# Per-batch Q, K and V projection of the attention layer rescheduled into a V-first, four-unit pipeline with wider SBUF buffers

A Trainium2 kernel in raw Bass, reviewed for correctness before it was run.

## The reference

~~~python
import numpy as np
import jax
import jax.numpy as jnp
def _softmax(x, axis=-1):
    return jax.nn.softmax(x, axis=axis)
def _gelu(x):
    return jax.nn.gelu(x, approximate=True)
def _silu(x):
    return jax.nn.silu(x)
def _sigmoid(x):
    return jax.nn.sigmoid(x)
def _layernorm(x, axis=-1, eps=1e-05):
    m = jnp.mean(x, axis=axis, keepdims=True)
    v = jnp.var(x, axis=axis, keepdims=True)
    return (x - m) / jnp.sqrt(v + eps)
def _scatter_add(tgt, idx, src, axis=0):
    return tgt.at[idx].add(src)
def _segment_sum(src, seg, n):
    return jax.ops.segment_sum(src, seg, n)
kernel_name = 'mk_recurrent_d2_jaxref_r4_5d888d'
def setup_inputs(seed: int=0):
    np.random.seed(seed)
    _w = jnp.asarray
    def _L0_attn_setup():
        import jax, jax.numpy as jnp
        import numpy as np
        DT_MIN, DT_MAX, STAB_EPS, RMS_EPS = (0.0001, 10.0, 1e-08, 1e-06)
        def soft_clamp(x, mn=DT_MIN, mx=DT_MAX):
            center = (mx + mn) / 2.0
            half = (mx - mn) / 2.0
            return center + half * jnp.tanh((x - center) / half)
        key = jax.random.key(seed)
        ks = jax.random.split(key, 8)
        B, L, D, N = (1, 1024, 256, 16)
        s = D ** (-0.5)
        x = jax.random.normal(ks[0], (B, L, D), jnp.float32)
        A_log = jnp.broadcast_to(jnp.log(jnp.arange(1, N + 1, dtype=jnp.float32)), (D, N))
        W_delta = jax.random.normal(ks[1], (D, D), jnp.float32) * s
        b_delta = jax.random.normal(ks[2], (D,), jnp.float32) * 0.1
        W_B = jax.random.normal(ks[3], (D, N), jnp.float32) * s
        W_C = jax.random.normal(ks[4], (D, N), jnp.float32) * s
        D_skip = jax.random.normal(ks[5], (D,), jnp.float32) * 0.1 + 1.0
        norm_weight = jnp.ones((D,), jnp.float32)
        return {'x': x, 'A_log': A_log, 'W_delta': W_delta, 'b_delta': b_delta, 'W_B': W_B, 'W_C': W_C, 'D_skip': D_skip, 'norm_weight': norm_weight}
    _L0_attn_in = _L0_attn_setup()
    def _L0_ffn_setup():
        import jax, jax.numpy as jnp
        import numpy as np
        D_MODEL = 256
        EXPERT_DIM = 128
        N_EXPERTS = 8
        TOP_K = 2
        def _sq_relu(h):
            return jnp.square(jax.nn.relu(h))
        key = jax.random.key(seed)
        ks = jax.random.split(key, 6)
        s = 0.02
        x = jax.random.normal(ks[0], (2, 512, D_MODEL), dtype=jnp.float32)
        Ws1 = jax.random.normal(ks[1], (D_MODEL, EXPERT_DIM), dtype=jnp.float32) * s
        Ws2 = jax.random.normal(ks[2], (EXPERT_DIM, D_MODEL), dtype=jnp.float32) * s
        W1 = jax.random.normal(ks[3], (N_EXPERTS, D_MODEL, EXPERT_DIM), dtype=jnp.float32) * s
        W2 = jax.random.normal(ks[4], (N_EXPERTS, EXPERT_DIM, D_MODEL), dtype=jnp.float32) * s
        Wr = jax.random.normal(ks[5], (D_MODEL, N_EXPERTS), dtype=jnp.float32) * s
        return {'x': x, 'Ws1': Ws1, 'Ws2': Ws2, 'W1': W1, 'W2': W2, 'Wr': Wr}
    _L0_ffn_in = _L0_ffn_setup()
    def _L1_attn_setup():
        import jax, jax.numpy as jnp
        import numpy as np
        EMBED_DIM = 256
        NUM_HEADS = 16
        EFF_HEADS = NUM_HEADS // 2
        HEAD_DIM = EMBED_DIM // NUM_HEADS
        LAMBDA_INIT = 0.8
        B, N = (2, 512)
        key = jax.random.key(seed)
        ks = jax.random.split(key, 14)
        s = 0.02
        return {'x': jax.random.normal(ks[0], (B, N, EMBED_DIM), dtype=jnp.float32), 'Wq': jax.random.normal(ks[1], (EMBED_DIM, EMBED_DIM), dtype=jnp.float32) * s, 'bq': jnp.zeros((EMBED_DIM,), dtype=jnp.float32), 'Wk': jax.random.normal(ks[2], (EMBED_DIM, EMBED_DIM), dtype=jnp.float32) * s, 'bk': jnp.zeros((EMBED_DIM,), dtype=jnp.float32), 'Wv': jax.random.normal(ks[3], (EMBED_DIM, EMBED_DIM), dtype=jnp.float32) * s, 'bv': jnp.zeros((EMBED_DIM,), dtype=jnp.float32), 'Wp': jax.random.normal(ks[4], (EMBED_DIM, EMBED_DIM), dtype=jnp.float32) * s, 'bp': jnp.zeros((EMBED_DIM,), dtype=jnp.float32), 'lambda_q1': jax.random.normal(ks[5], (EFF_HEADS, 1, HEAD_DIM), dtype=jnp.float32) * s, 'lambda_k1': jax.random.normal(ks[6], (EFF_HEADS, 1, HEAD_DIM), dtype=jnp.float32) * s, 'lambda_q2': jax.random.normal(ks[7], (EFF_HEADS, 1, HEAD_DIM), dtype=jnp.float32) * s, 'lambda_k2': jax.random.normal(ks[8], (EFF_HEADS, 1, HEAD_DIM), dtype=jnp.float32) * s}
    _L1_attn_in = _L1_attn_setup()
    def _L1_ffn_setup():
        import jax, jax.numpy as jnp
        import numpy as np
        B, C, D = (2, 512, 256)
        I = 512
        E, K = (8, 2)
        CF = 1.25
        key = jax.random.key(seed)
        k1, k2, k3, k4 = jax.random.split(key, 4)
        scale = 0.02
        return {'hidden_states': jax.random.normal(k1, (B, C, D), jnp.float32), 'Wg': jax.random.normal(k2, (E, D), jnp.float32) * scale, 'W1': jax.random.normal(k3, (E, D, 2 * I), jnp.float32) * scale, 'W2': jax.random.normal(k4, (E, I, D), jnp.float32) * scale}
    _L1_ffn_in = _L1_ffn_setup()
    _d = {'L0_attn_x': _L0_attn_in['x'], 'L0_attn_A_log': _L0_attn_in['A_log'], 'L0_attn_W_delta': _L0_attn_in['W_delta'], 'L0_attn_b_delta': _L0_attn_in['b_delta'], 'L0_attn_W_B': _L0_attn_in['W_B'], 'L0_attn_W_C': _L0_attn_in['W_C'], 'L0_attn_D_skip': _L0_attn_in['D_skip'], 'L0_attn_norm_weight': _L0_attn_in['norm_weight'], 'L0_ffn_Ws1': _L0_ffn_in['Ws1'], 'L0_ffn_Ws2': _L0_ffn_in['Ws2'], 'L0_ffn_W1': _L0_ffn_in['W1'], 'L0_ffn_W2': _L0_ffn_in['W2'], 'L0_ffn_Wr': _L0_ffn_in['Wr'], 'L1_attn_Wq': _L1_attn_in['Wq'], 'L1_attn_bq': _L1_attn_in['bq'], 'L1_attn_Wk': _L1_attn_in['Wk'], 'L1_attn_bk': _L1_attn_in['bk'], 'L1_attn_Wv': _L1_attn_in['Wv'], 'L1_attn_bv': _L1_attn_in['bv'], 'L1_attn_Wp': _L1_attn_in['Wp'], 'L1_attn_bp': _L1_attn_in['bp'], 'L1_attn_lambda_q1': _L1_attn_in['lambda_q1'], 'L1_attn_lambda_k1': _L1_attn_in['lambda_k1'], 'L1_attn_lambda_q2': _L1_attn_in['lambda_q2'], 'L1_attn_lambda_k2': _L1_attn_in['lambda_k2'], 'L1_ffn_Wg': _L1_ffn_in['Wg'], 'L1_ffn_W1': _L1_ffn_in['W1'], 'L1_ffn_W2': _L1_ffn_in['W2']}
    _x0 = _d['L0_attn_x']
    _d['L0_attn_x'] = jax.random.normal(jax.random.fold_in(jax.random.key(seed), 1), (4, 2048, 256), dtype=_x0.dtype)
    del _x0
    return _d
def reference(L0_attn_x, L0_attn_A_log, L0_attn_W_delta, L0_attn_b_delta, L0_attn_W_B, L0_attn_W_C, L0_attn_D_skip, L0_attn_norm_weight, L0_ffn_Ws1, L0_ffn_Ws2, L0_ffn_W1, L0_ffn_W2, L0_ffn_Wr, L1_attn_Wq, L1_attn_bq, L1_attn_Wk, L1_attn_bk, L1_attn_Wv, L1_attn_bv, L1_attn_Wp, L1_attn_bp, L1_attn_lambda_q1, L1_attn_lambda_k1, L1_attn_lambda_q2, L1_attn_lambda_k2, L1_ffn_Wg, L1_ffn_W1, L1_ffn_W2):
    def _L0_attn_ref(x, A_log, W_delta, b_delta, W_B, W_C, D_skip, norm_weight):
        import jax, jax.numpy as jnp
        import numpy as np
        DT_MIN, DT_MAX, STAB_EPS, RMS_EPS = (0.0001, 10.0, 1e-08, 1e-06)
        def soft_clamp(x, mn=DT_MIN, mx=DT_MAX):
            center = (mx + mn) / 2.0
            half = (mx - mn) / 2.0
            return center + half * jnp.tanh((x - center) / half)
        rms = jnp.sqrt(jnp.mean(x * x, axis=-1, keepdims=True) + RMS_EPS)
        xn = norm_weight * x / rms
        delta = soft_clamp(jax.nn.softplus(xn @ W_delta + b_delta))
        Bp = xn @ W_B
        C = xn @ W_C
        A = -jnp.exp(A_log)
        half_dA = 0.5 * delta[..., None] * A
        denom_inv = 1.0 / jnp.maximum(1.0 - half_dA, STAB_EPS)
        A_bar = (1.0 + half_dA) * denom_inv
        B_bar = jnp.sqrt(delta)[..., None] * Bp[:, :, None, :] * denom_inv
        Bx = B_bar * xn[..., None]
        def step(h, inp):
            a_t, bx_t, c_t = inp
            h = a_t * h + bx_t
            y_t = jnp.einsum('bdn,bn->bd', h, c_t)
            return (h, y_t)
        h0 = jnp.zeros((x.shape[0], A.shape[0], A.shape[1]), x.dtype)
        seq = (jnp.moveaxis(A_bar, 1, 0), jnp.moveaxis(Bx, 1, 0), jnp.moveaxis(C, 1, 0))
        _, ys = jax.lax.scan(step, h0, seq)
        y = jnp.moveaxis(ys, 0, 1) + D_skip * xn
        return y
    def _L0_ffn_ref(x, Ws1, Ws2, W1, W2, Wr):
        import jax, jax.numpy as jnp
        import numpy as np
        D_MODEL = 256
        EXPERT_DIM = 128
        N_EXPERTS = 8
        TOP_K = 2
        def _sq_relu(h):
            return jnp.square(jax.nn.relu(h))
        shape = x.shape
        xf = x.reshape(-1, D_MODEL)
        out_shared = _sq_relu(xf @ Ws1) @ Ws2
        logits = xf @ Wr
        top_vals, top_idx = jax.lax.top_k(logits, TOP_K)
        rw = jax.nn.softmax(top_vals.astype(jnp.float32), axis=-1).astype(x.dtype)
        onehot = jax.nn.one_hot(top_idx, N_EXPERTS, dtype=x.dtype)
        prob = jnp.einsum('tk,tke->te', rw, onehot)
        prob = jnp.trunc(prob)
        h = _sq_relu(jnp.einsum('td,edf->tef', xf, W1))
        y = jnp.einsum('tef,efd->ted', h, W2)
        out_routed = jnp.einsum('ted,te->td', y, prob)
        return (out_shared + out_routed).reshape(shape)
    def _L1_attn_ref(x, Wq, bq, Wk, bk, Wv, bv, Wp, bp, lambda_q1, lambda_k1, lambda_q2, lambda_k2):
        import jax, jax.numpy as jnp
        import numpy as np
        EMBED_DIM = 256
        NUM_HEADS = 16
        EFF_HEADS = NUM_HEADS // 2
        HEAD_DIM = EMBED_DIM // NUM_HEADS
        LAMBDA_INIT = 0.8
        B, N = (2, 512)
        Bb, Nn, C = x.shape
        H, H2, hd = (NUM_HEADS, EFF_HEADS, HEAD_DIM)
        scale = hd ** (-0.5)
        q = (x @ Wq.T + bq).reshape(Bb, Nn, H, hd).transpose(0, 2, 1, 3)
        k = (x @ Wk.T + bk).reshape(Bb, Nn, H, hd).transpose(0, 2, 1, 3)
        v = (x @ Wv.T + bv).reshape(Bb, Nn, H, hd).transpose(0, 2, 1, 3)
        q1, q2 = (q[:, :H2], q[:, H2:])
        k1, k2 = (k[:, :H2], k[:, H2:])
        v1, v2 = (v[:, :H2], v[:, H2:])
        l1 = jnp.exp(jnp.minimum((lambda_q1 * lambda_k1).sum((-1, -2)), 5.0))
        l2 = jnp.exp(jnp.minimum((lambda_q2 * lambda_k2).sum((-1, -2)), 5.0))
        lv = (l1 - l2 + LAMBDA_INIT).mean()
        a1 = jax.nn.softmax(jnp.einsum('bhnd,bhmd->bhnm', q1, k1) * scale, axis=-1)
        x1 = jnp.einsum('bhnm,bhmd->bhnd', a1, v1).transpose(0, 2, 1, 3).reshape(Bb, Nn, C // 2)
        a2 = jax.nn.softmax(jnp.einsum('bhnd,bhmd->bhnm', q2, k2) * scale, axis=-1)
        x2 = jnp.einsum('bhnm,bhmd->bhnd', a2, v2).transpose(0, 2, 1, 3).reshape(Bb, Nn, C // 2)
        out = jnp.concatenate([x1 - lv * x2, x2], axis=-1) @ Wp.T + bp
        return out
    def _L1_ffn_ref(hidden_states, Wg, W1, W2):
        import jax, jax.numpy as jnp
        import numpy as np
        B, C, D = (2, 512, 256)
        I = 512
        E, K = (8, 2)
        CF = 1.25
        Bx, Cx, d = hidden_states.shape
        N = Bx * Cx
        cap = int(N * K * CF / E)
        x = hidden_states.reshape(N, d)
        logits = x @ Wg.T
        top_v, top_i = jax.lax.top_k(logits, K)
        gates = jax.nn.softmax(top_v, axis=-1)
        flat_e = top_i.reshape(N * K)
        gates_f = gates.reshape(N * K)
        tok = jnp.repeat(jnp.arange(N), K)
        onehot = jax.nn.one_hot(flat_e, E, dtype=jnp.int32)
        pos = jnp.cumsum(onehot, axis=0) - 1
        pos_f = jnp.take_along_axis(pos, flat_e[:, None], axis=1)[:, 0]
        keep = pos_f < cap
        pos_safe = jnp.where(keep, pos_f, cap)
        exp_batches = jnp.zeros((E, cap, d), x.dtype).at[flat_e, pos_safe].set(x[tok], mode='drop')
        h = jnp.einsum('ecd,edf->ecf', exp_batches, W1)
        inp, gate = jnp.split(h, 2, axis=-1)
        h = jax.nn.gelu(inp, approximate=False) * gate
        exp_out = jnp.einsum('eci,eid->ecd', h, W2)
        gathered = exp_out[flat_e, jnp.minimum(pos_safe, cap - 1)]
        contrib = jnp.where(keep, gates_f, 0.0)[:, None] * gathered
        out = jax.ops.segment_sum(contrib, tok, num_segments=N)
        return out.reshape(Bx, Cx, d)
    x = L0_attn_x
    xn = _layernorm(x, axis=-1)
    s = _L0_attn_ref(xn, L0_attn_A_log, L0_attn_W_delta, L0_attn_b_delta, L0_attn_W_B, L0_attn_W_C, L0_attn_D_skip, L0_attn_norm_weight)
    g = _silu(_L0_ffn_ref(xn, L0_ffn_Ws1, L0_ffn_Ws2, L0_ffn_W1, L0_ffn_W2, L0_ffn_Wr))
    x = x + s * g
    xn = _layernorm(x, axis=-1)
    s = _L1_attn_ref(xn, L1_attn_Wq, L1_attn_bq, L1_attn_Wk, L1_attn_bk, L1_attn_Wv, L1_attn_bv, L1_attn_Wp, L1_attn_bp, L1_attn_lambda_q1, L1_attn_lambda_k1, L1_attn_lambda_q2, L1_attn_lambda_k2)
    g = _silu(_L1_ffn_ref(xn, L1_ffn_Wg, L1_ffn_W1, L1_ffn_W2))
    x = x + s * g
    return x
_drawn_inputs = setup_inputs
def setup_inputs(seed=0):
    import zlib
    import numpy as np
    out = dict(_drawn_inputs(seed))
    spreads = {'L0_attn_norm_weight': (1.0, 0.6),
     'L1_attn_bq': (0.0, 0.8),
     'L1_attn_bk': (0.0, 2.0),
     'L1_attn_bv': (0.0, 0.8),
     'L1_attn_bp': (0.0, 0.8)}
    factors = {'L0_attn_A_log': 4.697,
     'L0_attn_W_delta': 8.0,
     'L0_attn_b_delta': 8.0,
     'L0_attn_W_B': 2.945,
     'L0_attn_W_C': 2.91,
     'L0_attn_D_skip': 8.0,
     'L1_attn_Wq': 8.0,
     'L1_attn_Wk': 8.0,
     'L1_attn_Wv': 8.0,
     'L1_attn_Wp': 8.0,
     'L1_attn_lambda_q1': 21.831,
     'L1_attn_lambda_k1': 8.0,
     'L1_attn_lambda_q2': 8.0,
     'L1_attn_lambda_k2': 64.0,
     'L1_ffn_Wg': 8.0,
     'L1_ffn_W1': 8.0,
     'L1_ffn_W2': 8.0}
    for name, (base, spread) in spreads.items():
        noise = np.random.default_rng([zlib.crc32(name.encode()), seed]).standard_normal(out[name].shape)
        drawn = base * np.exp(spread * noise) if base else spread * noise
        out[name] = jnp.asarray(drawn.astype(out[name].dtype))
    for name, factor in factors.items():
        out[name] = (out[name] * factor).astype(out[name].dtype)
    return out
~~~

## The kernel before

This version passed the check below.

Parts that the change does not touch are left out, as marked.

~~~python
import numpy as np
import concourse.bass as bass
from concourse import mybir
from contextlib import ExitStack
from collections import namedtuple
F32 = mybir.dt.float32
BF16 = mybir.dt.bfloat16
I32 = mybir.dt.int32
U32 = mybir.dt.uint32
ALU = mybir.AluOpType
ACT = mybir.ActivationFunctionType
AX_X = mybir.AxisListType.X
P = 128
B, L, D = 4, 2048, 256
NS = 16
T = B * L
KD = D // P
TILES = L // P
HALF = L // 2
BANK = 512
DT_MIN, DT_MAX, RMS_EPS, LN_EPS = 0.0001, 10.0, 1e-06, 1e-05
CENTER, HALFSPAN = (DT_MAX + DT_MIN) / 2.0, (DT_MAX - DT_MIN) / 2.0
LN2 = 0.6931471805599453
E0, F0 = 8, 128
def named(**parts):
    return namedtuple("Parts", parts)(**parts)
def stage_sems(nc, ctx, stage, names):
    found = {n: ctx.enter_context(nc.semaphore(f"{stage}_{n}")) for n in names.split()}
# ... lines 29 to 37 left out
def prepare_batch(nc, b, io, m):
    with ExitStack() as ctx:
# ... lines 40 to 45 left out
        with nc.Block() as block:
            @block.sync
            def _(sp):
                sp.dma_start(m.x[:], io.x[bass.ts(b, 1), :, :].rearrange("o (i p) d -> p (o i) d", p=P)).then_inc(s.x_in, 16)
                sp.wait_ge(s.x_in, 16)
                sp.dma_start(io.xd[bass.ts(b, SLOTS // B), :].rearrange("(p q) d -> p q d", p=P),
                             m.zero.unsqueeze(1).to_broadcast([P, SLOTS // B // P, D])).then_inc(s.zeroed, 16)
                sp.wait_ge(s.zeroed, 16)
            @block.vector
            def _(dve):
                dve.wait_ge(s.x_in, 16)
                for i in range(TILES):
                    dve.bn_stats(stats[:, i, :], m.x[:, i, :]).then_inc(s.stats, 1)
# ... lines 59 to 70 left out
                for i in range(TILES):
                    dve.tensor_scalar(x0[:, i, :], m.x[:, i, :], mv[:, i, 0:1], sm[:, 1, i:i + 1],
                                      ALU.subtract, ALU.mult).then_inc(s.x0, 1)
                dve.wait_ge(s.rr, 1)
                for i in range(TILES):
                    dve.wait_ge(s.x0, i + 1)
                    dve.tensor_scalar(xr[:, i, :], x0[:, i, :], sm[:, 5, i:i + 1], None, ALU.mult).then_inc(s.xr, 1)
                for g in range(4):
                    for k in range(KD):
# ... lines 80 to 85 left out
                dve.tensor_scalar(m.lnd[:], m.lnd[:], HALFSPAN, CENTER, ALU.mult, ALU.add).then_inc(s.delta, 1)
                dve.wait_ge(s.p1, 1)
                dve.tensor_tensor(r1, bcx, m.bc3[:], ALU.subtract).then_inc(s.r1, 1)
                dve.wait_ge(s.sq, 1)
                dve.tensor_tensor(m.u[:], t1, m.xrT[:], ALU.mult).then_inc(s.u, 1)
                dve.wait_ge(s.p2, 1)
                dve.tensor_tensor(bcx, r1, p2, ALU.subtract).then_inc(s.r2, 1)
                dve.wait_ge(s.r1, 1)
                dve.tensor_copy(m.bc3[32:64, :], r1[32:64, :]).then_inc(s.r2, 1)
                dve.wait_ge(s.r2, 2)
                dve.tensor_copy(m.bc3[64:96, :], bcx[64:96, :]).then_inc(s.r2, 1)
            @block.scalar
            def _(act):
                act.wait_ge(s.mv, TILES)
                act.activation(sm[:, 0, :], mv[:, :, 1], ACT.Sqrt, bias=m.eps[:, 0:1]).then_inc(s.root, 1)
                act.wait_ge(s.ms, 2)
                act.activation(sm[:, 4, :], sm[:, 3, :], ACT.Sqrt, bias=m.eps[:, 1:2]).then_inc(s.root2, 1)
                for g in range(4):
                    for k in range(KD):
                        act.wait_ge(s.turned, g * KD + k + 1)
                        act.copy(m.x0T[:, k, bass.ts(g, BANK)], m.bank[g * KD + k][:, :]).then_inc(s.evac_a, 1)
                for j in range(8):
                    k, g = j // 4, j % 4
                    act.wait_ge(s.z, j + 1)
                    act.activation(m.lnd[:, k, bass.ts(g, BANK)], m.bank[j][:, :], ACT.Identity,
                                   bias=m.bd[:, k:k + 1]).then_inc(s.zb, 1)
                act.wait_ge(s.zb, 8)
                act.activation(t1, m.lnd[:], ACT.Abs).then_inc(s.t_abs, 1)
                act.wait_ge(s.t_abs, 1)
                act.activation(t1, t1, ACT.Exp, scale=-1.0).then_inc(s.t_exp, 1)
                act.wait_ge(s.t_exp, 1)
                act.activation(t1, t1, ACT.Ln, bias=1.0).then_inc(s.t_ln, 1)
                for g in range(4):
                    act.wait_ge(s.bc, g + 1)
                    act.copy(bcx[:, bass.ts(g, BANK)], m.bank[g][0:96, :]).then_inc(s.bcx, 1)
                act.wait_ge(s.bcx, 4)
                act.copy(m.bc3[:], bcx).then_inc(s.p1, 1)
                act.wait_ge(s.sp, 1)
                act.activation(m.lnd[:], m.lnd[:], ACT.Tanh, scale=1.0 / HALFSPAN, bias=m.eps[:, 2:3]).then_inc(s.th, 1)
                act.wait_ge(s.r1, 1)
                act.copy(p2, r1).then_inc(s.p2, 1)
                act.wait_ge(s.delta, 1)
                act.activation(m.lnd[:], m.lnd[:], ACT.Ln).then_inc(s.lnd, 1)
# ... lines 129 to 155 left out
def scan_half(nc, half, m):
    with ExitStack() as ctx:
# ... lines 158 to 165 left out
        with nc.Block() as block:
# ... lines 167 to 199 left out
            def _(act):
                def bc_out(it, j):
                    act.wait_ge(s.bc_psum, 2 * it + 1)
                    act.wait_ge(s.w, 2 * it - 2)
                    act.copy(Bs[j], pB[:].rearrange("p a b -> p (a b)")).then_inc(s.bc_sbuf, 1)
                    act.wait_ge(s.bc_psum, 2 * it + 2)
                    act.wait_ge(s.hc, 2 * it - 2)
                    act.copy(Cs[j], pC[:].rearrange("p a b -> p (a b)")).then_inc(s.bc_sbuf, 1)
                def decays(n, it, first=False):
                    for k in range(KD):
                        if not first:
                            act.wait_ge(s.bx, 2 * it - 1 + k)
                        act.activation(inv[k], m.lnd[:, k, t0:t0 + HALF], ACT.Sigmoid, scale=-1.0,
                                       bias=m.ainv[:, k, bass.ds(n, 1)]).then_inc(s.inv, 1)
                        if not first:
                            act.wait_ge(s.h, 2 * it - 1 + k)
                        act.activation(dec[k], m.lnd[:, k, t0:t0 + HALF], ACT.Tanh, scale=-0.5,
                                       bias=m.adec[:, k, bass.ds(n, 1)]).then_inc(s.decay, 1)
                for it in range(2):
                    act.wait_ge(s.bc_psum, 2 * it + 1)
                    act.copy(Bs[it], pB[:].rearrange("p a b -> p (a b)")).then_inc(s.bc_sbuf, 1)
                    act.wait_ge(s.bc_psum, 2 * it + 2)
                    act.copy(Cs[it], pC[:].rearrange("p a b -> p (a b)")).then_inc(s.bc_sbuf, 1)
                    decays(it, it, first=(it == 0))
                with act.Fori(1, NS // 2) as pair:
# ... lines 225 to 228 left out
                for k in range(KD):
                    act.copy(m.sT[:, k, t0:t0 + HALF], y[k][:].rearrange("p a b -> p (a b)")).then_inc(s.y_out, 1)
            @block.gpsimd
            def _(pool):
# ... lines 233 to 319 left out
def first_router(nc, m):
    with ExitStack() as ctx:
        s = stage_sems(nc, ctx, "first_router", "logit top diff ex s1 s2 prob pmax count flag")
        lg, top, t = m.lg, m.top, m.small
        with nc.Block() as block:
# ... lines 325 to 334 left out
            def _(dve):
# ... lines 336 to 340 left out
                dve.wait_ge(s.top, 1 + TILES)
                dve.tensor_tensor(t[:, 0, :], top[:, :, 1], top[:, :, 0], ALU.subtract).then_inc(s.diff, 1)
                dve.wait_ge(s.ex, 1)
                dve.tensor_scalar(t[:, 2, :], t[:, 1, :], 1.0, None, ALU.add).then_inc(s.s1, 1)
# ... lines 345 to 369 left out
def finish_batch(nc, b, io, m):
    with ExitStack() as ctx:
# ... lines 372 to 375 left out
        with nc.Block() as block:
            @block.scalar
            def _(act):
                act.activation(sig, m.nat[:], ACT.Sigmoid).then_inc(s.sig, 1)
                act.wait_ge(s.mv, TILES)
                act.activation(sm[:, 0, :], mv[:, :, 1], ACT.Sqrt, bias=m.eps[:, 0:1]).then_inc(s.root, 1)
                for g in range(4):
                    for k in range(KD):
                        act.wait_ge(s.turned2, g * KD + k + 1)
                        act.copy(m.x0T[:, k, bass.ts(g, BANK)], m.bank[g * KD + k][:, :]).then_inc(s.evac, 1)
            @block.tensor
            def _(pe):
# ... lines 388 to 401 left out
            def _(dve):
# ... lines 403 to 408 left out
                for i in range(TILES):
                    dve.wait_ge(s.g, i + 1)
                    dve.tensor_tensor(m.x[:, i, :], m.x[:, i, :], sig[:, i, :], ALU.add).then_inc(s.x1, 1)
                for i in range(TILES):
                    dve.wait_ge(s.x1, i + 1)
                    dve.bn_stats(stats[:, i, :], m.x[:, i, :]).then_inc(s.stats, 1)
                for i in range(TILES):
# ... lines 416 to 420 left out
                for i in range(TILES):
                    dve.tensor_scalar(xn[:, i, :], m.x[:, i, :], mv[:, i, 0:1], sm[:, 1, i:i + 1],
                                      ALU.subtract, ALU.mult).then_inc(s.xn, 1)
            @block.sync
            def _(sp):
                sp.wait_ge(s.x1, TILES)
                sp.dma_start(io.x1[bass.ts(b, 1), :, :].rearrange("o (i p) d -> p (o i) d", p=P), m.x[:]).then_inc(s.stored, 16)
                sp.wait_ge(s.xn, TILES)
                sp.dma_start(io.xn[bass.ts(b, 1), :, :].rearrange("o (i p) d -> p (o i) d", p=P), xn).then_inc(s.stored, 16)
                sp.wait_ge(s.evac, 8)
                for k in range(KD):
                    sp.dma_start(io.xnT[bass.ts(b, 1), k, :, :].rearrange("o p t -> p (o t)"), m.x0T[:, k, :]).then_inc(s.stored, 16)
                sp.wait_ge(s.stored, 64)
        s.clear()
def build_first_layer(nc, io):
    with ExitStack() as ctx:
        t = {}
        def sb(name, shape, dt=F32):
            made = ctx.enter_context(nc.sbuf_tensor("l0_" + name, shape, dt))
# ... lines 440 to 493 left out
        ps = ctx.enter_context(nc.psum_tensor("l0_ps", [P, 8, BANK], F32))
# ... lines 495 to 512 left out
CAP = int(T * 2 * 1.25 / E1)
SLOTS = E1 * CAP
ROWS = 512
BLOCKS = CAP // ROWS
FAR = float(1 << 20)
def route_batch(nc, b, j, io, m):
    with ExitStack() as ctx:
# ... lines 520 to 522 left out
        with nc.Block() as block:
            @block.sync
            def _(sp):
                for k in range(KD):
                    sp.dma_start(m.xT[:, k, :], io.xnT[bass.ts(b, 1), k, :, :].rearrange("o p t -> p (o t)")).then_inc(s.x_in, 16)
                sp.dma_start(m.xn[:, j, :, :], io.xn[bass.ts(b, 1), :, :].rearrange("o (i p) d -> p (o i) d", p=P)).then_inc(s.x_in, 16)
                sp.wait_ge(s.gates, 4)
                sp.dma_start(io.places[bass.ts(b, 1), :, :, :].rearrange("o p k i -> (o p) k i"), m.gidx).then_inc(s.kept, 16)
# ... lines 531 to 533 left out
            def _(pe):
                pe.wait_ge(s.x_in, 48)
                for i in range(TILES):
                    for c in range(KD):
# ... lines 538 to 607 left out
def run_experts(nc, io, m):
    with ExitStack() as ctx:
        s = stage_sems(nc, ctx, "exp", "w0 w1 x0 x1 turned xt hid gelu prod out y st0 st1 wfree")
        wl, xl, st = (s.w0, s.w1), (s.x0, s.x1), (s.st0, s.st1)
        TURN, HID = [m.bank[0], m.bank[1]], [m.pair[1], m.pair[2]]
        Y = m.pair[3]
        T0, X0, H0, G0, O0, Y0, S0 = 4, 2, 8, 2, 4, 2, 16
        PER = 2 * BLOCKS
        with nc.Block() as block:
# ... lines 617 to 689 left out
            def _(act):
                act.sem_inc(s.xt, X0)
                def evac(n, c):
                    act.wait_ge(s.hid, 4 * n - 4 + H0)
                    for k in range(KD):
                        act.wait_ge(s.turned, 2 * n + k + 1 + T0)
                        act.copy(m.xt[:, c % 2, k, :], TURN[k]).then_inc(s.xt, 1)
                act.wait_ge(s.hid, H0)
                for k in range(KD):
                    act.wait_ge(s.turned, k + 1 + T0)
                    act.copy(m.xt[:, 0, k, :], TURN[k]).then_inc(s.xt, 1)
                with act.Fori(0, E1 // 2) as g:
                    for c in range(PER):
# ... lines 703 to 726 left out
def build_second_ffn(nc, io):
    with ExitStack() as ctx:
        t = {}
        def sb(name, shape, dt=F32, c=ctx):
            t[name] = c.enter_context(nc.sbuf_tensor("ff_" + name, shape, dt))[:]
        ps = ctx.enter_context(nc.psum_tensor("ff_ps", [P, 8, BANK], F32))
# ... lines 733 to 737 left out
        with ExitStack() as c2:
            sb("xT", [P, KD, L], F32, c2); sb("xn", [P, 2, TILES, D], F32, c2)
            sb("wg", [P, KD, E1], F32, c2); sb("before", [P, P], F32, c2); sb("ones", [P, P], F32, c2)
            sb("eid", [P, E1], F32, c2); sb("count", [P, E1, TILES], F32, c2)
            sb("lg", [P, TILES, E1], F32, c2); sb("top", [P, TILES, 8], F32, c2); sb("idx", [P, TILES, 8], U32, c2)
            sb("fidx", [P, 2, TILES], F32, c2); sb("oh", [P, 3, TILES, E1], F32, c2); sb("pos", [P, TILES, E1], F32, c2)
            sb("base", [P, E1, TILES + 1], F32, c2); sb("tmp", [P, 8, TILES], F32, c2); sb("sidx", [P, 2, 2, TILES], U32, c2)
            sb("diff", [P, 2, TILES], F32, c2)
            m = named(**t)
            s = stage_sems(nc, c2, "ff_load", "w_in")
            with nc.Block() as block:
                @block.sync
                def _(sp):
                    for t, v in ((m.ident, io.ident), (m.wg, io.WgT.rearrange("(c p) n -> p c n", p=P)), (m.before, io.before),
                                 (m.eid, io.eid)):
                        sp.dma_start(t, v).then_inc(s.w_in, 16)
                    sp.wait_ge(s.w_in, 64)
                @block.vector
                def _(dve):
                    dve.memset(m.sidx[:, 1, :, :], int(FAR))
                    dve.memset(m.xn[:, 1, :, :], 0.0)
                    dve.memset(m.ones, 1.0)
                    dve.memset(m.base, 0.0)
            s.clear()
            t["scattered"] = c2.enter_context(nc.semaphore("scattered"))
            m = named(**t)
            with nc.Fori(0, B // 2) as pair:
                for j in range(2):
                    route_batch(nc, 2 * pair + j, j, io, m)
            with nc.Block() as block:
                @block.gpsimd
                def _(pool):
                    scatter(pool, 1, io, m)
                    pool.wait_ge(m.scattered, (B + 1) * (16 * 2 * TILES))
        with ExitStack() as c2:
            sb("w1", [P, 2, KD, 2 * I1], F32, c2); sb("w2", [P, 2, 4, D], F32, c2)
            sb("xin", [P, 2, 4, D], F32, c2); sb("xt", [P, 2, KD, ROWS], F32, c2)
            sb("g", [P, 2, ROWS], F32, c2); sb("ht", [P, 2, 4, ROWS], F32, c2); sb("yout", [P, 2, 4, D], F32, c2)
            m = named(**t)
            run_experts(nc, io, m)
H1, HD = 16, 16
SCALE = HD ** -0.5
LAMBDA_INIT = 0.8
HEADS = B * H1
STACK = 6 * HD
QB = 1024
KT = L // P
FT = 4
PARTS_Q, PARTS_K = ((0, 3), (0, 2), (0, 1)), ((0, 3), (1, 2), (2, 1))
def project_batch(nc, b, io, m):
    with ExitStack() as ctx:
        s = stage_sems(nc, ctx, "project", "x_in proj out p1 r1 p2 p3 v v_out stored")
        full, p1, p2, p3, r1 = m.full, m.p1, m.p2, m.p3, m.r1
        with nc.Block() as block:
            @block.sync
            def _(sp):
                for k in range(KD):
                    sp.dma_start(m.xT[:, k, :], io.xnT[bass.ts(b, 1), k, :, :].rearrange("o p t -> p (o t)")).then_inc(s.x_in, 16)
                for w, dst in enumerate((io.qp, io.kp)):
                    for part, t, done in ((0, p1, s.p1), (1, p2, s.p2), (2, p3, s.p3)):
                        sp.wait_ge(done, w + 1)
                        for k in range(KD):
                            v = dst[bass.ts(b, 1), 8 * k:8 * k + 8, part, :, :].rearrange("o h d t -> (o h) d t")
                            sp.dma_start(v, t[:, k, :]).then_inc(s.stored, 16)
                sp.wait_ge(s.v_out, TILES)
                sp.dma_start(io.vp[bass.ts(b, 1), :, :, :].rearrange("o h p t -> p (o h) t"),
                             m.v.rearrange("p h i c -> p h (i c)")).then_inc(s.stored, 16)
                sp.wait_ge(s.stored, 16 * 13)
            @block.tensor
            def _(pe):
                pe.wait_ge(s.x_in, 32)
                for w, wt in enumerate((m.wq, m.wk)):
                    for j in range(8):
                        k, g = j // 4, j % 4
                        if w:
                            pe.wait_ge(s.out, j + 1)
                        for c in range(KD):
                            mm = pe.matmul(m.bank[j], wt[:, c, bass.ts(k, P)], m.xT[:, c, bass.ts(g, BANK)],
                                           start=(c == 0), stop=(c == KD - 1))
                        mm.then_inc(s.proj, 1)
                pe.wait_ge(s.out, 16)
                for i in range(TILES):
                    if i >= 8:
                        pe.wait_ge(s.v_out, i - 7)
                    for c in range(KD):
                        mm = pe.matmul(m.bank[i % 8][:, 0:D], m.xT[:, c, bass.ts(i, P)], m.wv[:, c, :],
                                       start=(c == 0), stop=(c == KD - 1))
                    mm.then_inc(s.v, 1)
            @block.scalar
            def _(act):
                for w, bias in enumerate((m.bq, m.bk)):
                    for j in range(8):
                        k, g = j // 4, j % 4
                        act.wait_ge(s.proj, 8 * w + j + 1)
                        if w:
                            act.wait_ge(s.r1, 1)
                        act.activation(full[:, k, bass.ts(g, BANK)], m.bank[j], ACT.Identity, bias=bias[:, k:k + 1]).then_inc(s.out, 1)
                    act.wait_ge(s.out, 8 * w + 8)
                    if w:
                        act.wait_ge(s.stored, 16 * 6)
                    act.copy(p1, full).then_inc(s.p1, 1)
                    act.wait_ge(s.r1, w + 1)
                    act.copy(p2, r1).then_inc(s.p2, 1)
            @block.vector
            def _(dve):
                for w in range(2):
                    dve.wait_ge(s.p1, w + 1)
                    if w:
                        dve.wait_ge(s.p3, w)
                    dve.tensor_tensor(r1, full, p1, ALU.subtract).then_inc(s.r1, 1)
                    dve.wait_ge(s.p2, w + 1)
                    dve.wait_ge(s.r1, w + 1)
                    dve.tensor_tensor(p3, r1, p2, ALU.subtract).then_inc(s.p3, 1)
                for i in range(TILES):
                    dve.wait_ge(s.v, i + 1)
                    dve.tensor_tensor(m.v[:, :, i, 0:HD], m.bank[i % 8][:, 0:D].rearrange("p (h d) -> p h d", d=HD),
                                      m.bv.rearrange("p (h d) -> p h d", d=HD), ALU.add).then_inc(s.v_out, 1)
        s.clear()
def combine_experts(pool, io, m):
    PARTS = TILES // FT
    MOVED = 16 * (2 * FT + 1)
    pool.memset(m.units, 1.0).then_inc(m.gate_ready, 1)
    pool.wait_ge(m.gate_ready, 1)
    with pool.Fori(0, B) as b:
        pool.dma_start(m.gidx, io.places[bass.ts(b, 1), :, :, :].rearrange("o p k i -> (o p) k i")).then_inc(m.looked_up, 16)
        pool.dma_start(m.gate_in, io.gates[bass.ts(b, 1), :, :, :].rearrange("o p k i -> (o p) k i")).then_inc(m.looked_up, 16)
        pool.wait_ge(m.looked_up, 32 * (b + 1))
        pool.tensor_tensor(m.gate, m.gate_in, m.units, ALU.mult).then_inc(m.gate_ready, 1)
        for part in range(PARTS):
            done = PARTS * b + part
            for i in range(FT):
                for k in range(2):
                    place = m.gidx[:, k, FT * part + i:FT * part + i + 1]
                    pool.indirect_dma_start(m.y[:, k, i, :], None, io.yd, bass.IndirectOffsetOnAxis(ap=place, axis=0),
                                            bounds_check=SLOTS - 1, oob_is_err=False).then_inc(m.moved, 16)
            pool.wait_ge(m.gate_ready, b + 2)
            pool.wait_ge(m.moved, MOVED * done + 32 * FT)
            gates = m.gate[:, :, bass.ts(part, FT)].unsqueeze(3).to_broadcast([P, 2, FT, D])
            pool.tensor_tensor(m.y, m.y, gates, ALU.mult).then_inc(m.gated, 1)
            pool.wait_ge(m.gated, done + 1)
            pool.tensor_tensor(m.fsum, m.y[:, 0, :, :], m.y[:, 1, :, :], ALU.add).then_inc(m.summed, 1)
            pool.wait_ge(m.summed, done + 1)
            pool.dma_start(io.f[bass.ts(b, 1), :, part, :].rearrange("o p n -> (o p) n"),
                           m.fsum.rearrange("p i d -> p (i d)")).then_inc(m.moved, 16)
    pool.wait_ge(m.moved, MOVED * PARTS * B)
def attend(nc, io, m):
    with ExitStack() as ctx:
        s = stage_sems(nc, ctx, "att", "init loaded v_loaded score ex av o_copy o2 ring ring_free mpart mfin mneg mhi mlo mrow rec a_out")
        S, O, ring = [m.pair[0], m.pair[1]], m.pair[2], [m.bank[6], m.bank[7]]
        NRING = 34
        PRO = 65
        EX0, AV0, RF0 = 2, 4, 2
        ROUND, QUARTER, LAG = 4, 256, 6
        with nc.Block() as block:
            @block.sync
            def _(sp):
                def load(h, buf):
                    src_q, src_k = io.qp.rearrange("b h n d t -> (b h) n d t"), io.kp.rearrange("b h n d t -> (b h) n d t")
                    row = 0
                    for (q0, nq), (k0, nk) in zip(PARTS_Q, PARTS_K):
                        sp.dma_start(m.qs[row:row + HD * nq, buf, :],
                                     src_q[bass.ds(h, 1), q0:q0 + nq, :, :].rearrange("o n d t -> (o n d) t")).then_inc(s.loaded, 16)
                        for r in range(nq):
# ... lines 901 to 910 left out
                LOAD = 16 * 9
# ... lines 912 to 941 left out
            def _(pe):
                def peak(i, c, buf, n, wait):
                    pe.wait_ge(s.ring_free, wait)
                    pe.matmul(ring[n % 2], m.qs[0:STACK, buf, bass.ts(i, P)], m.ks[0:STACK, buf, bass.ts(c, BANK)],
                              start=True, stop=True).then_inc(s.ring, 1)
                def turn(n, wait, mf):
# ... lines 948 to 964 left out
                LOAD = 16 * 9
# ... lines 966 to 977 left out
                for q in range(ROUND):
                    for bank in range(2):
                        pe.matmul(O[32 * q:32 * q + 32, bank, :], m.vst[:, 1, q, :], m.E[:, 8 + q, bass.ts(bank, BANK)],
                                  start=True, stop=True, skip_group_check=True)
                def step(h, t, j, half):
# ... lines 983 to 1024 left out
            def _(act):
                act.sem_inc(s.ex, EX0)
                def copy_out(t, bank):
                    act.wait_ge(s.av, 8 * t + 2 + bank + AV0)
                    act.wait_ge(s.o2, t + 1)
                    act.copy(m.osb[:, bass.ts(bank, BANK)], O[:, bank, :]).then_inc(s.o_copy, 1)
                def step(t):
                    for kt in range(KT):
# ... lines 1033 to 1044 left out
            def _(dve):
# ... lines 1046 to 1054 left out
                def turn(t, n, ready, rows_out):
# ... lines 1056 to 1061 left out
                    dve.wait_ge(s.mhi, t + 1)
                    dve.tensor_tensor(m.mrow[:, 1, :], m.mneg[:], m.mrow[:, 0, :], ALU.subtract).then_inc(s.mlo, 1)
                def normalise(slot, half, t, n, ready):
                    dve.wait_ge(s.ring, ready)
# ... lines 1066 to 1105 left out
def output_batch(nc, b, io, m):
    with ExitStack() as ctx:
        s = stage_sems(nc, ctx, "output", "f_in x_in mix turned evac out s_out sig silu prod sum stored")
        PARTS = TILES // FT
        with nc.Block() as block:
            @block.vector
            def _(dve):
                for g in range(PARTS):
                    for k in range(KD):
                        src = m.A[:, bass.ds(b * H1 + 1 + 8 * k, 8), :, :]
                        for i in range(FT * g, FT * (g + 1)):
                            dst = m.mix[:, i, bass.ts(k, P)].rearrange("p (h d) -> p h d", d=HD)
                            if k == 0:
                                x2 = m.A[:, bass.ds(b * H1 + 9, 8), :, :]
                                dve.scalar_tensor_tensor(dst, x2[:, :, i, :], m.nlam[:, 0:1], src[:, :, i, :],
                                                         ALU.mult, ALU.add).then_inc(s.mix, 1)
                            else:
                                dve.tensor_copy(dst, src[:, :, i, :]).then_inc(s.mix, 1)
                for g in range(PARTS):
                    tiles = bass.ts(g, FT)
# ... lines 1126 to 1132 left out
            def _(pool):
# ... lines 1134 to 1137 left out
                for g in range(PARTS):
                    tiles = bass.ts(g, FT)
                    pool.wait_ge(s.x_in, 16)
                    pool.wait_ge(s.prod, g + 1)
                    pool.tensor_tensor(m.x1[:, tiles, :], m.x1[:, tiles, :], m.s[:, tiles, :], ALU.add).then_inc(s.sum, 1)
            @block.tensor
            def _(pe):
# ... lines 1145 to 1149 left out
                        t.then_inc(s.turned, 1)
                pe.wait_ge(s.evac, 8)
                for i in range(TILES):
                    if i >= 8:
                        pe.wait_ge(s.s_out, i - 7)
                    for c in range(KD):
                        mm = pe.matmul(m.bank[i % 8][:, 0:D], m.outT[:, c, bass.ts(i, P)], m.wp[:, c, :],
                                       start=(c == 0), stop=(c == KD - 1))
                    mm.then_inc(s.out, 1)
            @block.scalar
            def _(act):
                act.wait_ge(s.f_in, 16)
                for g in range(PARTS):
                    tiles = bass.ts(g, FT)
                    act.activation(m.sig[:, tiles, :], m.f[:, tiles, :], ACT.Sigmoid).then_inc(s.sig, 1)
                for g in range(4):
                    for k in range(KD):
                        act.wait_ge(s.turned, g * KD + k + 1)
                        act.copy(m.outT[:, k, bass.ts(g, BANK)], m.bank[g * KD + k]).then_inc(s.evac, 1)
            @block.sync
            def _(sp):
                sp.dma_start(m.f, io.f[bass.ts(b, 1), :, :, :].rearrange("o p g (i d) -> (o p) (g i) d", d=D)).then_inc(s.f_in, 16)
                sp.dma_start(m.x1, io.x1[bass.ts(b, 1), :, :].rearrange("o (i p) d -> p (o i) d", p=P)).then_inc(s.x_in, 16)
                out = io.out[bass.ts(b, 1), :, :].rearrange("o (i p) d -> p (o i) d", p=P)
                for g in range(PARTS):
                    sp.wait_ge(s.sum, g + 1)
                    sp.dma_start(out[:, bass.ts(g, FT), :], m.x1[:, bass.ts(g, FT), :]).then_inc(s.stored, 16)
                sp.wait_ge(s.stored, 16 * PARTS)
        s.clear()
def build_attention(nc, io):
    with ExitStack() as ctx:
        t = {}
        def sb(name, shape, dt=F32, c=ctx):
            t[name] = c.enter_context(nc.sbuf_tensor("at_" + name, shape, dt))[:]
        ps = ctx.enter_context(nc.psum_tensor("at_ps", [P, 8, BANK], F32))
        t["bank"] = [ps[:, i, :] for i in range(8)]
        t["pair"] = [ps[:, 2 * i:2 * i + 2, :] for i in range(4)]
        sb("ident", [P, P])
        sb("wp", [P, KD, D]); sb("bp", [P, D])
        sb("nlam", [P, 1])
        m = named(**t)
        with ExitStack() as c2:
            for n in ("wq", "wk", "wv"):
                sb(n, [P, KD, D], F32, c2)
            sb("bq", [P, KD], F32, c2); sb("bk", [P, KD], F32, c2); sb("bv", [P, D], F32, c2)
            sb("xT", [P, KD, L], F32, c2); sb("full", [P, KD, L], F32, c2); sb("r1", [P, KD, L], F32, c2)
            for n in ("p1", "p2", "p3"):
                sb(n, [P, KD, L], BF16, c2)
            sb("v", [P, H1, TILES, 32], F32, c2)
            sb("lam", [P, 4, P], F32, c2); sb("lsum", [P, 6, 8], F32, c2); sb("lm", [P, 2], F32, c2)
            m = named(**t)
            s = stage_sems(nc, c2, "at_load", "w_in prod sum low ex diff mean")
            with nc.Block() as block:
                @block.sync
                def _(sp):
                    loads = [(m.ident, io.ident), (m.wq, io.WqT.rearrange("(c p) n -> p c n", p=P)), (m.wk, io.WkT.rearrange("(c p) n -> p c n", p=P)),
                             (m.wv, io.WvT.rearrange("(c p) n -> p c n", p=P)), (m.wp, io.WpT.rearrange("(c p) n -> p c n", p=P)),
                             (m.bv, io.bv.partition_broadcast(P)), (m.bp, io.bp.partition_broadcast(P))]
                    for n, v in enumerate((io.lambda_q1, io.lambda_k1, io.lambda_q2, io.lambda_k2)):
                        loads.append((m.lam[:, n, :], v.rearrange("a b c -> (a b c)").partition_broadcast(P)))
                    with nc.allow_non_contiguous_dma(reason="columns of 128 numbers"):
                        for t, v in ((m.bq, io.bq), (m.bk, io.bk)):
                            sp.dma_start(t, v.rearrange("(c p) -> p c", p=P)).then_inc(s.w_in, 16)
                        for t, v in loads:
                            sp.dma_start(t, v).then_inc(s.w_in, 16)
                    sp.wait_ge(s.w_in, 16 * 13)
                @block.vector
                def _(dve):
                    dve.memset(m.v, 0.0).then_inc(s.prod, 1)
                    dve.wait_ge(s.prod, 1)
                    dve.memset(m.v[:, :, :, HD:HD + 1], 1.0).then_inc(s.prod, 1)
                    dve.wait_ge(s.w_in, 16 * 13)
                    for n in range(2):
                        dve.tensor_tensor(m.lam[:, 2 * n, :], m.lam[:, 2 * n, :], m.lam[:, 2 * n + 1, :], ALU.mult).then_inc(s.prod, 1)
                    dve.wait_ge(s.prod, 4)
                    for n in range(2):
                        dve.tensor_reduce(m.lsum[:, n, :], m.lam[:, 2 * n, :].rearrange("p (h d) -> p h d", d=HD), AX_X, ALU.add).then_inc(s.sum, 1)
                    dve.wait_ge(s.sum, 2)
                    dve.tensor_scalar(m.lsum[:, 2:4, :], m.lsum[:, 0:2, :], 5.0, None, ALU.min).then_inc(s.low, 1)
                    dve.wait_ge(s.ex, 1)
                    dve.tensor_tensor(m.lsum[:, 0, :], m.lsum[:, 4, :], m.lsum[:, 5, :], ALU.subtract).then_inc(s.diff, 1)
                    dve.wait_ge(s.diff, 1)
                    dve.tensor_scalar(m.lsum[:, 1, :], m.lsum[:, 0, :], LAMBDA_INIT, None, ALU.add).then_inc(s.diff, 1)
                    dve.wait_ge(s.diff, 2)
                    dve.tensor_reduce(m.lm[:, 0:1], m.lsum[:, 1, :], AX_X, ALU.add).then_inc(s.mean, 1)
                    dve.wait_ge(s.mean, 1)
                    dve.tensor_scalar(m.nlam, m.lm[:, 0:1], -1.0 / 8, None, ALU.mult).then_inc(s.mean, 1)
                @block.scalar
                def _(act):
                    act.wait_ge(s.low, 1)
                    act.activation(m.lsum[:, 4:6, :], m.lsum[:, 2:4, :], ACT.Exp).then_inc(s.ex, 1)
            s.clear()
            with nc.Fori(0, B) as b:
# ... lines 1243 to 1245 left out
        with ExitStack() as c2:
# ... lines 1247 to 1256 left out
            for n in ("looked_up", "gate_ready", "moved", "gated", "summed"):
                t[n] = c2.enter_context(nc.semaphore(n))
            m = named(**t)
            s = stage_sems(nc, c2, "at_sel", "sel_in")
            with nc.Block() as block:
                @block.sync
# ... lines 1263 to 1267 left out
        with ExitStack() as c2:
            sb("outT", [P, KD, L], F32, c2)
            sb("mix", [P, TILES, D], F32, c2)
            for n in ("s", "f", "sig", "x1"):
                sb(n, [P, TILES, D], F32, c2)
            m = named(**t)
# ... lines 1274 to 1279 left out
def kernel(**inputs):
# ... lines 1281 to 1285 left out
    def put(name, x):
        x = np.ascontiguousarray(x)
        arrays[f"in_{name}"] = x
        drams[name] = nc.dram_tensor(f"in_{name}", x.shape, mybir.dt.from_np(x.dtype), kind="ExternalInput").ap()
    def scratch(name, shape, dt):
        drams[name] = nc.dram_tensor(name, shape, dt, kind="Internal").ap()
    for name, x in inputs.items():
        layer, part, short = name.split("_", 2)
        if layer == "L0":
            put(short, x)
        elif part == "attn" and short[0] == "W":
            put(short + "T", np.asarray(x).T)
        elif part == "attn":
            put(short, x)
        elif short == "Wg":
            put("WgT", np.asarray(x).T)
        else:
            put("e" + short, x)
    put("ident", np.eye(P, dtype=np.float32))
# ... lines 1305 to 1313 left out
    put("eid", np.tile(np.arange(E1, dtype=np.float32), (P, 1)))
    scratch("x1", (B, L, D), F32)
    scratch("xn", (B, L, D), F32)
    scratch("xnT", (B, KD, P, L), F32)
    scratch("qp", (B, H1, 3, HD, L), BF16)
    scratch("kp", (B, H1, 3, HD, L), BF16)
    scratch("vp", (B, H1, P, TILES * 32), F32)
    scratch("f", (B, P, TILES // FT, FT * D), F32)
# ... lines 1322 to 1325 left out
    drams["out"] = nc.dram_tensor("out_0", (B, L, D), F32, kind="ExternalOutput").ap()
# ... lines 1327 to 1330 left out
~~~

## The change

The projection stage is reordered so that the engines overlap. `xnT` arrives in four column quarters with a semaphore each, and V is projected first so that its store starts early. Q and K are then handled as four units of 128 output rows: TensorE fills banks, ScalarE evacuates and rounds to bf16, VectorE forms residuals, and SP stores each of the three bf16 parts as soon as it is ready. `full`, `r1`, `p1`, `p2` and `p3` get one slot per unit, so no slot is reused within a batch.

~~~diff
--- before.py
+++ after.py
@@ -785,74 +785,84 @@
 FT = 4
 PARTS_Q, PARTS_K = ((0, 3), (0, 2), (0, 1)), ((0, 3), (1, 2), (2, 1))
 def project_batch(nc, b, io, m):
     with ExitStack() as ctx:
-        s = stage_sems(nc, ctx, "project", "x_in proj out p1 r1 p2 p3 v v_out stored")
-        full, p1, p2, p3, r1 = m.full, m.p1, m.p2, m.p3, m.r1
+        s = stage_sems(nc, ctx, "project", "x0 x1 x2 x3 proj out p1 r1 p2 p3 v v_out stored")
+        full, r1, parts = m.full, m.r1, (m.p1, m.p2, m.p3)
+        UNITS = 2 * KD
+        x_in = (s.x0, s.x1, s.x2, s.x3)
         with nc.Block() as block:
             @block.sync
             def _(sp):
-                for k in range(KD):
-                    sp.dma_start(m.xT[:, k, :], io.xnT[bass.ts(b, 1), k, :, :].rearrange("o p t -> p (o t)")).then_inc(s.x_in, 16)
-                for w, dst in enumerate((io.qp, io.kp)):
-                    for part, t, done in ((0, p1, s.p1), (1, p2, s.p2), (2, p3, s.p3)):
-                        sp.wait_ge(done, w + 1)
-                        for k in range(KD):
-                            v = dst[bass.ts(b, 1), 8 * k:8 * k + 8, part, :, :].rearrange("o h d t -> (o h) d t")
-                            sp.dma_start(v, t[:, k, :]).then_inc(s.stored, 16)
+                for g in range(4):
+                    for k in range(KD):
+                        sp.dma_start(m.xT[:, k, bass.ts(g, BANK)], io.xnT[bass.ts(b, 1), k, :, bass.ts(g, BANK)].rearrange("o p t -> p (o t)")).then_inc(x_in[g], 16)
+                def store(u, part, done):
+                    w, k = u // KD, u % KD
+                    sp.wait_ge(done, u + 1)
+                    v = (io.qp, io.kp)[w][bass.ts(b, 1), 8 * k:8 * k + 8, part, :, :].rearrange("o h d t -> (o h) d t")
+                    sp.dma_start(v, parts[part][:, u, :]).then_inc(s.stored, 16)
                 sp.wait_ge(s.v_out, TILES)
                 sp.dma_start(io.vp[bass.ts(b, 1), :, :, :].rearrange("o h p t -> p (o h) t"),
                              m.v.rearrange("p h i c -> p h (i c)")).then_inc(s.stored, 16)
-                sp.wait_ge(s.stored, 16 * 13)
+                for u in range(UNITS + 1):
+                    if u < UNITS:
+                        store(u, 0, s.p1)
+                    if u:
+                        store(u - 1, 1, s.p2)
+                        store(u - 1, 2, s.p3)
+                sp.wait_ge(s.stored, 16 * (1 + 3 * UNITS))
             @block.tensor
             def _(pe):
-                pe.wait_ge(s.x_in, 32)
-                for w, wt in enumerate((m.wq, m.wk)):
-                    for j in range(8):
-                        k, g = j // 4, j % 4
-                        if w:
-                            pe.wait_ge(s.out, j + 1)
-                        for c in range(KD):
-                            mm = pe.matmul(m.bank[j], wt[:, c, bass.ts(k, P)], m.xT[:, c, bass.ts(g, BANK)],
-                                           start=(c == 0), stop=(c == KD - 1))
-                        mm.then_inc(s.proj, 1)
-                pe.wait_ge(s.out, 16)
-                for i in range(TILES):
+                for i in range(TILES):
+                    if i % 4 == 0:
+                        pe.wait_ge(x_in[i // 4], 32)
                     if i >= 8:
                         pe.wait_ge(s.v_out, i - 7)
                     for c in range(KD):
                         mm = pe.matmul(m.bank[i % 8][:, 0:D], m.xT[:, c, bass.ts(i, P)], m.wv[:, c, :],
                                        start=(c == 0), stop=(c == KD - 1))
                     mm.then_inc(s.v, 1)
+                for u in range(UNITS):
+                    w, k = u // KD, u % KD
+                    for g in range(4):
+                        n = 4 * u + g
+                        if n < 8:
+                            pe.wait_ge(s.v_out, TILES - 8 + n + 1)
+                        else:
+                            pe.wait_ge(s.out, n - 7)
+                        for c in range(KD):
+                            mm = pe.matmul(m.bank[n % 8], (m.wq, m.wk)[w][:, c, bass.ts(k, P)], m.xT[:, c, bass.ts(g, BANK)],
+                                           start=(c == 0), stop=(c == KD - 1))
+                        mm.then_inc(s.proj, 1)
             @block.scalar
             def _(act):
-                for w, bias in enumerate((m.bq, m.bk)):
-                    for j in range(8):
-                        k, g = j // 4, j % 4
-                        act.wait_ge(s.proj, 8 * w + j + 1)
-                        if w:
-                            act.wait_ge(s.r1, 1)
-                        act.activation(full[:, k, bass.ts(g, BANK)], m.bank[j], ACT.Identity, bias=bias[:, k:k + 1]).then_inc(s.out, 1)
-                    act.wait_ge(s.out, 8 * w + 8)
-                    if w:
-                        act.wait_ge(s.stored, 16 * 6)
-                    act.copy(p1, full).then_inc(s.p1, 1)
-                    act.wait_ge(s.r1, w + 1)
-                    act.copy(p2, r1).then_inc(s.p2, 1)
+                for u in range(UNITS + 1):
+                    if u < UNITS:
+                        w, k = u // KD, u % KD
+                        for g in range(4):
+                            n = 4 * u + g
+                            act.wait_ge(s.proj, n + 1)
+                            act.activation(full[:, u, bass.ts(g, BANK)], m.bank[n % 8], ACT.Identity, bias=(m.bq, m.bk)[w][:, k:k + 1]).then_inc(s.out, 1)
+                        act.wait_ge(s.out, 4 * (u + 1))
+                        act.copy(m.p1[:, u, :], full[:, u, :]).then_inc(s.p1, 1)
+                    if u:
+                        act.wait_ge(s.r1, u)
+                        act.copy(m.p2[:, u - 1, :], r1[:, u - 1, :]).then_inc(s.p2, 1)
             @block.vector
             def _(dve):
-                for w in range(2):
-                    dve.wait_ge(s.p1, w + 1)
-                    if w:
-                        dve.wait_ge(s.p3, w)
-                    dve.tensor_tensor(r1, full, p1, ALU.subtract).then_inc(s.r1, 1)
-                    dve.wait_ge(s.p2, w + 1)
-                    dve.wait_ge(s.r1, w + 1)
-                    dve.tensor_tensor(p3, r1, p2, ALU.subtract).then_inc(s.p3, 1)
                 for i in range(TILES):
                     dve.wait_ge(s.v, i + 1)
                     dve.tensor_tensor(m.v[:, :, i, 0:HD], m.bank[i % 8][:, 0:D].rearrange("p (h d) -> p h d", d=HD),
                                       m.bv.rearrange("p (h d) -> p h d", d=HD), ALU.add).then_inc(s.v_out, 1)
+                for u in range(UNITS + 1):
+                    if u < UNITS:
+                        dve.wait_ge(s.p1, u + 1)
+                        dve.tensor_tensor(r1[:, u, :], full[:, u, :], m.p1[:, u, :], ALU.subtract).then_inc(s.r1, 1)
+                    if u:
+                        dve.wait_ge(s.p2, u)
+                        dve.wait_ge(s.r1, u)
+                        dve.tensor_tensor(m.p3[:, u - 1, :], r1[:, u - 1, :], m.p2[:, u - 1, :], ALU.subtract).then_inc(s.p3, 1)
         s.clear()
 def combine_experts(pool, io, m):
     PARTS = TILES // FT
     MOVED = 16 * (2 * FT + 1)
@@ -1191,11 +1201,11 @@
         with ExitStack() as c2:
             for n in ("wq", "wk", "wv"):
                 sb(n, [P, KD, D], F32, c2)
             sb("bq", [P, KD], F32, c2); sb("bk", [P, KD], F32, c2); sb("bv", [P, D], F32, c2)
-            sb("xT", [P, KD, L], F32, c2); sb("full", [P, KD, L], F32, c2); sb("r1", [P, KD, L], F32, c2)
+            sb("xT", [P, KD, L], F32, c2); sb("full", [P, 2 * KD, L], F32, c2); sb("r1", [P, 2 * KD, L], F32, c2)
             for n in ("p1", "p2", "p3"):
-                sb(n, [P, KD, L], BF16, c2)
+                sb(n, [P, 2 * KD, L], BF16, c2)
             sb("v", [P, H1, TILES, 32], F32, c2)
             sb("lam", [P, 4, P], F32, c2); sb("lsum", [P, 6, 8], F32, c2); sb("lm", [P, 2], F32, c2)
             m = named(**t)
             s = stage_sems(nc, c2, "at_load", "w_in prod sum low ex diff mean")
~~~

## The check

The check is the build for the chip, then a run in the instruction-level simulator with its race detector on. The run must end, and the outputs must be finite and agree with the reference within bounds. The ways it can end:

A. it passes
B. a data race: two accesses to the same memory (SBUF, PSUM or DRAM) that nothing orders, a PSUM bank conflict among them
C. a semaphore race: a wait that different increments can meet, or an increment or clear that is not ordered with a wait and can change what the wait sees
D. deadlock or hang: instructions wait on each other for ever, whether the build finds the cycle, the simulator stops, or the run times out
E. NaN or inf turns up in an output or on the way
F. wrong values: finite, but they differ from the reference by more than the check allows
G. a read of memory that was never written or still holds another tile's data, or an access out of bounds
H. the build refuses the kernel: no space, an operand or instruction that the hardware rules do not allow, or a check of the builder such as low-precision accumulation
I. the chip stops the program with an error

## The review, before the run

The review follows one batch trip with `KD = 2`, `UNITS = 4` and `TILES = 16`, then the loop back edge.

**PSUM reuse (highest risk, since the order of V and Q/K is reversed).**
- V tile i uses `m.bank[i % 8][:, 0:D]`. For i >= 8 TensorE waits for `v_out >= i - 7`, which is the evacuation of tile i-8 from that bank.
- Q/K group n = 4u+g uses bank n % 8. For n < 8 the last user is V tile 8+n, whose evacuation brings `v_out` to 9+n. The code waits for `TILES - 8 + n + 1` = 9+n, ending at 16 for n = 7.
- For n >= 8, `pe.wait_ge(s.out, n - 7)` covers ScalarE's read of group n-8. ScalarE issues groups in order and is the only writer of `out`.
- ScalarE reads bank n % 8 only after `proj >= n + 1`. No two engines meet in a bank.
- Each accumulation is a closed `start`/`stop` pair, so a 512-column group over an old 256-column one is harmless.

**Input load.**
- Each of `x0` to `x3` gets two DMAs of 16, and TensorE waits for the full 32. No partial count of a shared DMA semaphore is used.
- Tile i reads columns 128i to 128i+127, inside quarter i // 4, and the wait sits at i = 0, 4, 8 and 12. Q/K matmuls come after all four waits.
- The `(o t)` rearrange has o of size 1, as in the old code. The runs are 2048 bytes.

**Residual chain.**
- `p1[u]` is written after `out >= 4(u+1)`, so all four quarters of `full[u]` are complete.
- VectorE computes `r1[u]` after `p1 >= u+1`; that wait also covers `full[u]` through ScalarE's own wait.
- ScalarE copies `p2[u-1]` after `r1 >= u`.
- VectorE writes `p3[u-1]` after both `p2 >= u` and `r1 >= u`. The second wait closes the same-engine read-after-write that program order does not, a hazard the Trainium skill's VectorE page (DVE Perf Modes) describes.
- Every unit has its own slot, so dropping the old `stored >= 16 * 6` and `p3` guards leaves no write-after-read within a trip.

**Deadlock.**
- VectorE does all 16 V tiles first; they depend only on TensorE's V phase.
- At step u, ScalarE needs `r1 >= u`. VectorE produces that in the first half of its step u-1, which needs only `p1 >= u` and the earlier `p2` counts.
- TensorE group 8 needs `out >= 1`, which ScalarE gives without waiting on VectorE.
- No compute engine waits on SP, and SP's order p1[u], p2[u-1], p3[u-1] matches production order.

**Counts and clear.**
- `stored` receives one V store plus 3 × 4 part stores, 13 × 16 = 208. The final wait is `16 * (1 + 3 * UNITS)` = 208.
- Final values are proj 16, out 16, v 16, v_out 16, and p1, r1, p2, p3 at 4 each. Each is waited for at its final value by some engine before the block ends and `s.clear()` runs.
- Apart from the DMA ones, each semaphore has a single incrementing engine.

**Back edge.** The next trip overwrites `xT`, `m.v` and the parts after the block end. All stores have been waited for, and the last matmuls are followed by waiters. The unchanged stages rely on the same block ordering.

**Layout.** u // KD selects q or k, and u % KD selects the 128-row half. Weights, bias columns and destination heads `8 * k:8 * k + 8` use the same split. The ones column and zeros of `m.v` are untouched. The split arithmetic is element for element as before, so numerics do not move.

**SBUF space.** Bytes per partition:
- `full` and `r1`: 32768 each.
- The three bf16 parts: 16384 each.
- `v`: 32768.
- `xT`: 16384.
- wq/wk/wv: 6144.
- The rest: about 7 KB.

The total is about 177 KB, against roughly 208 KiB usable per the Trainium skill's SBUF page.

**Least trusted place.** The V-to-Q/K bank hand-over at `pe.wait_ge(s.v_out, TILES - 8 + n + 1)`, where an off-by-one would race. The numbers above come out exact.

Chances: A 94%, B 2%, C 1%, D 1%, E 0%, F 1%, G 0%, H 1%, I 0%.

Forecast: A.

## The result

The version passed the check.

## Why

The run passed, so the orderings below are the explanation. Apart from the unchanged stages, which the earlier version's pass covers, they are read from the code; no run with a part removed is shown.

**Bank hand-over from V to Q/K.** V tile i and Q/K group n use banks `i % 8` and `n % 8`. The last V tile in the bank of group n (n < 8) is tile 8 + n. VectorE evacuates tiles in order, so its read is finished at `v_out` = 9 + n. `pe.wait_ge(s.v_out, TILES - 8 + n + 1)` asks for exactly that: 9 for group 0 and 16 for group 7. Without the `+ 1`, group 0 would have passed on tile 7's evacuation, and TensorE could have written bank 0 under VectorE's read of tile 8.

**Bank reuse within Q/K.** Group n >= 8 follows group n - 8. ScalarE's read of that group brings `out` to n - 7, the number in `pe.wait_ge(s.out, n - 7)`. One lower, and group 8 would wait for 0 and race with the read of group 0.

**Input quarters.** Each quarter has a semaphore with two DMAs of 16, and TensorE asks for 32. Had one semaphore with rising thresholds served all eight DMAs, early completions of later quarters could have filled a count meant for an earlier one. The Trainium skill's DMA page (DMA: Bandwidth & Descriptors) describes this. With a semaphore each, 32 means both loads have landed. SP issues all eight before its first wait, so the waits can be met.

**Unit slots.** The old code reused the parts and guarded `p1` with `act.wait_ge(s.stored, 16 * 6)`. That guard is gone. What replaces it is the size: `2 * KD` slots indexed by `u`, with `UNITS` = 4. Had the parts kept `KD` slots indexed by `u % KD`, the `p1` copy of unit 2 could have overwritten unit 0's slot while its store was still reading, since no wait on ScalarE depends on `stored`.

**The skewed chain.** At its step u, ScalarE writes `p1[u]` first and only then waits for `r1 >= u`. VectorE computes residual u - 1 in the first half of its step u - 1, needing only `p1 >= u` and earlier `p2` counts. Neither waits for something that lies behind its own wait. A slip to `u + 1` in the `r1` wait would have asked for 5 at the last step, where `r1` ends at 4, and hung. `dve.wait_ge(s.r1, u)` orders VectorE's own write of `r1` before its later read; the `p2` wait in front of it already implies this, since ScalarE waits for the same `r1` count before it writes `p2`.

**Counts and the clear.** `stored` gets 1 + 12 DMAs, 208, and SP waits for 208 before the block ends. The compute semaphores each reach a final value that some engine waits for, so `s.clear()` meets no outstanding increment. The wait on `stored` also protects `m.v` and the parts in the next trip of the batch loop.

**Numerics and space.** Each 128-row half goes through the same operations as before, so values do not move. The block needs about 177 KB per partition, within the usable size, and the build accepted it.

The evidence does not settle whether the new schedule is faster; no timing is shown. It also does not say which of these orderings were close in simulated time.

## On a chip

Not run on a chip. By the Trainium skill's PSUM page a bank collision there raises an error and can corrupt data, but within a trip every bank reuse waits on an increment attached to the evacuating instruction, and every evacuation on one attached to the last matmul into that bank, so the code gives no reason to expect one. How long the stage takes on a chip rests on nothing shown.

## The review in hindsight

The forecast was right, and the deciding step was the bank count: the review set "brings `v_out` to 9+n" beside `TILES - 8 + n + 1` and found them equal for all eight hand-overs, then did the same for `n - 7`. Tying the removed `stored` guard to the new slot count closed the other place where a fault was likely.

One statement is too broad: "No compute engine waits on SP." TensorE waits on `x_in[i // 4]`, which SP's load DMAs raise. What holds is narrower. No compute engine waits on a store, and SP issues its loads ahead of its first wait. The conclusion about deadlock stands on that order in the SP program.

## What to carry to other kernels

When the phases of a stage change places, recompute each bank's last user before each first write and compare the wait value with that user's evacuation count, at both ends of the range. When a guard against buffer reuse is removed, find the added slots that make it unnecessary and check that the index really covers them, stores in flight included. When a load is split so that compute can start early, give each piece its own DMA semaphore and wait for its full count.
